# A change to a kernel

A Trainium2 kernel in raw Bass. Each change is traced through the code before it is run; then its result is given, and at the end why.

## The inputs

From the reference program:

~~~python
kernel_name = 'mk_vit_tower_d1_tok_img768_r4_be7ed4'
~~~

The reference program's inputs, by name, type and shape:

~~~text
x: float32 [64, 224, 224, 3]
L0_tok_W: float32 [768, 192]
L0_tok_b: float32 [192]
L0_attn_Wq: float32 [192, 192]
L0_attn_Wk: float32 [192, 192]
L0_attn_Wv: float32 [192, 192]
L0_attn_Wproj: float32 [192, 192]
L0_ffn_Wr: float32 [192, 8]
L0_ffn_w1: float32 [8, 192, 768]
L0_ffn_w3: float32 [8, 192, 768]
L0_ffn_w2: float32 [8, 768, 192]
L0_ffn_s1: float32 [192, 768]
L0_ffn_s3: float32 [192, 768]
L0_ffn_s2: float32 [768, 192]
~~~

## The kernel

This version passes the check below. Parts that the changes do not touch are left out, as marked.

~~~python
from contextlib import ExitStack
import numpy as np
import concourse.bass as bass
from concourse import mybir
ALU = mybir.AluOpType
ACT = mybir.ActivationFunctionType
AX = mybir.AxisListType
F32 = mybir.dt.float32
F16 = mybir.dt.float16
U32 = mybir.dt.uint32
I32 = mybir.dt.int32
B, GRID, PATCH = 64, 14, 16
S = GRID * GRID
N = B * S
D, NH, HD = 192, 12, 16
DP = PATCH * PATCH * 3
KP = DP // 128
TP = S // 2
UT = 4 * TP
UNITS = N // UT
PER = N // 128
E, INNER = 8, 768
MI = INNER // 128
CAP = -(-N * 2 * 5 // (E * 4))
SLOTS = E * CAP
EU = CAP // UT
KD = D // 2
# ... lines 28 to 31 left out
QK_SCALE = 2.0 ** 5
QW = 64
# ... lines 34 to 38 left out
FAR = S - NEAR
HELD = 64
# ... lines 41 to 49 left out
class Tally:
    def __init__(self):
        self.base, self.n = 0, 0
    def step(self, ins, sem):
        self.n += 1
        ins.then_inc(sem, 1)
# ... lines 56 to 64 left out
LN1T, QK, VV, YT, PROJ, X2T, ROUTE, TOK = (
# ... lines 66 to 79 left out
NB = 2
PAIRS = 2 * NH // 2
LAG = 4
ST = 512
SHARED = -(-N // ST)
TAIL = N - (SHARED - 1) * ST
XT = 128
XR = CAP // 8 - 3 * XT
XU = 3 * XT + XR
XUNITS = E * CAP // XU
XR16 = -(-XR // 16) * 16
SPARE = 3 * XT + XR16
def fills(kind, u, pos):
    def jobs(kind, before=99):
        return sum(1 for p in TURNS[kind] if p % NB == pos % NB and p < before)
    count = sum(jobs(k) for k in KINDS[:KINDS.index(kind)]) + jobs(kind, pos) + 1
    if kind == "mid":
        return count + (u - 1) * jobs("mid")
    return count + ((MIDS - 1) * jobs("mid") if KINDS.index(kind) > KINDS.index("mid") else 0)
# ... lines 99 to 103 left out
    return (kind in ("first", "mid", "late", "last"), kind in ("pro", "first", "mid", "late"),
            kind in ("mid", "late", "last", "end"), kind in ("pre", "pro", "first", "mid"))
# ... lines 106 to 128 left out
def over(ap, shape):
    while ap.ndim < len(shape):
        ap = ap.unsqueeze(1)
    return ap.to_broadcast(shape)
# ... lines 133 to 145 left out
    if kind in ("pro", "first"):
        return 1
    return prior + 2 if ahead else prior + 2 - slot
def attention(nc, dram):
    with ExitStack() as ctx:
        def sb(name, shape, dt=F32):
            return ctx.enter_context(nc.sbuf_tensor(name, shape, dt))
        def sem(name):
            return ctx.enter_context(nc.semaphore(name))
        def ps(name):
            return ctx.enter_context(nc.psum_tensor(name, [128, 512], F32))
# ... lines 157 to 159 left out
        w_qkv = sb("w_qkv", [KD, 2 * 3 * D])
        w_proj = sb("w_proj", [KD, 2 * D])
        w_route = sb("w_route", [128, 2 * E])
        rope = sb("rope", [128, 2 * 2 * (HD // 2)])
        ident = sb("ident", [128, 128])
        causal = sb("causal", [128, MASKED])
        zeros = sb("zeros", [128, SPARE * D // 128])
        h_new = [sb(f"h_new{s}", [128, 4, D]) for s in range(2)]
        h = [sb(f"h{s}", [128, 4, D]) for s in range(2)]
# ... lines 169 to 176 stand in the diff
        v = [sb(f"v{s}", [128, 4, NH, VW]) for s in range(2)]
        v_held = [sb(f"v_held{s}", [128, 2, 2, NH * VW]) for s in range(2)]
        x_pair = sb("x_pair", [128, 4, 2, PACKED])
        weights = sb("weights", [128, 4, 2, PACKED])
        x_product = sb("x_product", [128, 2, PACKED])
        recip = sb("recip", [128, 2, PACKED])
        den = sb("den", [128, 2, 2 * NH])
        y = sb("y", [128, 4, NH, HD])
        y_t = sb("y_t", [KD, 2 * UT + PAD])
# ... lines 186 to 194 left out
        bank = [ps(f"bank{b}") for b in range(NB)]
        score = [ctx.enter_context(nc.psum_tensor(f"score{b}", [128, 2, 512], F32)) for b in range(2)]
        y_sum = [ps(f"y_sum{b}") for b in range(2)]
        consts_in, zeroed, zero_set = sem("consts_in"), sem("zeroed"), sem("zero_set")
        patches_in = [sem(f"patches_in{s}") for s in range(2)]
        full = [sem(f"bank_full{b}") for b in range(NB)]
        free = [sem(f"bank_free{b}") for b in range(NB)]
        names = ("normed_ready roped scored copied_out gelued crossed multiplied_x inverted weighted floored attended "
                 "y_ready qk_rotated qk_hi spread_ready rstd_ready x2_ready vector_steps presets spacer biased h_kept x2t_spacer")
        (normed_ready, roped, scored, copied_out, gelued, crossed, multiplied_x, inverted, weighted, floored, attended,
         y_ready, qk_rotated, qk_hi, spread_ready, rstd_ready, x2_ready, vec, presets, spacer, biased, h_kept, x2t_spacer) = (
             map(sem, names.split()))
        rows_out = [sem(f"rows_out{s}") for s in range(2)]
        x2t_out = [sem(f"x2t_out{s}") for s in range(2)]
        logits_out = [sem(f"logits_out{s}") for s in range(2)]
        qk_turned = [[sem(f"qk_turned{i}{s}") for s in range(2)] for i in range(2)]
        held_in = [sem(f"held_in{s}") for s in range(2)]
# ... lines 212 to 215 left out
        def _(sp):
            for s in range(2):
                sp.dma_start(patches[s][:, 0:KP * UT], dram["patches"][s * 128:(s + 1) * 128, :]).then_inc(patches_in[s], 16)
            for dst, src in constants:
                sp.dma_start(dst[:], dram[src]).then_inc(consts_in, 16)
            def turn(kind, u, prior, slot):
                prev = 1 - slot
                pairs, has_next, has_prev, has_tokens = parts_of(kind)
# ... lines 224 to 228 left out
                if has_next:
# ... lines 230 to 232 left out
                    for pos in VV:
                        sp.wait_ge(free[pos % NB], fills(kind, u, pos))
                        sp.sem_inc(x2t_spacer, 1)
                    for b in range(2):
                        held = v_held[prev][HELD * b:HELD * b + HELD, :, b, :]
                        part = v[prev][0:HELD].rearrange("p (i b) h d -> p i b (h d)", b=2)[:, :, b, :]
                        sp.dma_start(held, part).then_inc(held_in[prev], 16)
# ... lines 240 to 259 left out
                if has_prev:
                    for pos in X2T:
                        sp.wait_ge(free[pos % NB], fills(kind, u, pos))
# ... lines 263 to 266 left out
                    sp.wait_ge(free[pos % NB], fills(kind, u, pos))
                    sp.sem_inc(x2t_spacer, 1)
                    sp.dma_start(dram["logits"][:, bass.ds((u - 1) * UT, UT)], logits[prev][:]).then_inc(logits_out[prev], 16)
# ... lines 270 to 275 left out
        def _(act):
# ... lines 277 to 280 left out
            act.dma_start(dram["table"].rearrange("(v s) c -> v (s c)", s=XU), dram["empty_table"]).then_inc(zeroed, 16)
            def turn(kind, u, prior, slot):
                prev = 1 - slot
                pairs, has_next, has_prev, has_tokens = parts_of(kind)
                def copy_out(pos, dst, rows, cols=UT):
                    act.wait_ge(full[pos % NB], fills(kind, u, pos))
                    nc.scalar.copy(dst, bank[pos % NB][0:rows, 0:cols]).then_inc(free[pos % NB], 1)
                def copy_scores(u, n, opens):
                    pair = PAIRS * u + n
                    act.wait_ge(scored, pair + 1)
                    if not opens:
                        act.wait_ge(weighted, pair - 3)
                    nc.scalar.activation(x_pair[:, n % 4], score[n % 2][:, :, 0:PACKED], ACT.Copy,
                                         scale=QK_SCALE ** -2).then_inc(copied_out, 1)
                for n in range(PAIRS):
                    if pairs and n < PAIRS - 1:
# ... lines 297 to 302 stand in the diff
                        if kind != "first" or n >= 4:
# ... lines 304 to 312 stand in the diff
                    if n in (3, 4) and has_next:
                        for t in range(2 * n - 6, 2 * n - 4):
                            copy_out(QK[t], qk_raw[:, t, :], 128, 2 * D)
                    if n in (4, 5) and has_next:
# ... lines 317 to 319 left out
                        act.wait_ge(full[pos % NB], fills(kind, u, pos))
# ... lines 321 to 324 left out
                        last.then_inc(free[pos % NB], 1)
# ... lines 326 to 328 left out
                    if n in (6, 7) and has_next:
                        if kind != "pro":
                            act.wait_ge(qk_turned[n - 6][slot], 32 * turned_uses(kind, u, prior, slot, False))
                        for t in range(2 * n - 12, 2 * n - 10):
                            act.wait_ge(qk_rotated, 4 * u + 5 + t)
                            for a, parts in ((0, slice(0, 3, 2)), (1, slice(0, 2))):
                                src = rotated[:, t, a * NH:(a + 1) * NH, :].unsqueeze(2).to_broadcast([128, NH, 2, HD])
                                nc.scalar.copy(heads_of(qk[:, t], a)[:, :, parts, :], src).then_inc(qk_hi, 1)
# ... lines 337 to 351 left out
        def _(dve):
            chain = Tally()
            def step(ins):
                chain.step(ins, vec)
            def settle():
                dve.wait_ge(vec, chain.value)
# ... lines 358 to 362 left out
            for s in range(2):
                nc.vector.memset(v[s][:], 1.0).then_inc(presets, 1)
                nc.vector.memset(v_held[s][:], 0.0).then_inc(presets, 1)
                nc.vector.memset(patches[s][:, KP * UT:KP * UT + PAD], 0.0).then_inc(presets, 1)
# ... lines 367 to 377 left out
            tables = rope[:].rearrange("p (a c f) -> p a c f", a=2, c=2)
# ... lines 379 to 389 left out
            def norm(which, nth, src, dst, ready):
                dve.wait_ge(rstd_ready, nth)
                for t in range(4):
                    nc.vector.tensor_scalar(dst[:, t, :], src[:, t, :], moments[:, which, t, 0:1],
                                            rstd[:, which, t:t + 1], ALU.subtract, ALU.mult).then_inc(ready, 1)
            def multiply_x(u, n):
                dve.wait_ge(copied_out, PAIRS * u + n + 1)
                nc.vector.scalar_tensor_tensor(x_product[:, n % 2], x_pair[:, n % 4, 0], SCORE_SCALE / 2,
                                               x_pair[:, n % 4, 1], ALU.mult, ALU.mult).then_inc(multiplied_x, 1)
            def weigh(u, n):
                dve.wait_ge(crossed, PAIRS * u + n + 1)
                dve.wait_ge(inverted, PAIRS * u + n + 1)
                nc.vector.tensor_tensor(weights[:, n % 4], weights[:, n % 4], over(recip[:, n % 2], [128, 2, PACKED]),
                                        ALU.mult).then_inc(weighted, 1)
            def floor(u, n):
                dve.wait_ge(weighted, PAIRS * u + n + 1)
                masked = weights[:, n % 4, :, 0:MASKED]
                nc.vector.scalar_tensor_tensor(masked, masked, FLOOR, over(causal[:], [128, 2, MASKED]),
                                               ALU.max, ALU.mult).then_inc(floored, 1)
            def outputs(u, image):
# ... lines 410 to 416 left out
                nc.vector.tensor_tensor(out, sums[:, :, 0:HD], den[:, 1, :].unsqueeze(2).to_broadcast([128, 2 * NH, HD]),
                                        ALU.mult).then_inc(y_ready, 1)
            def turn(kind, u, prior, slot):
                prev = 1 - slot
                pairs, has_next, has_prev, has_tokens = parts_of(kind)
                def out_of(jobs):
                    for pos in jobs[-NB:]:
                        dve.wait_ge(free[pos % NB], fills(kind, u, pos))
                for n in range(PAIRS):
                    if pairs:
                        pair = PAIRS * u + n
                        if n < PAIRS - 1:
                            if kind != "first" or n >= 1:
                                dve.wait_ge(inverted, pair)
                            multiply_x(u, n + 1)
                        elif has_next:
                            dve.wait_ge(inverted, pair)
# ... lines 434 to 438 left out
                    if pairs:
                        dve.wait_ge(multiplied_x, pair + 1)
                        if kind != "first" or n >= 2:
                            dve.wait_ge(weighted, pair - 1)
# ... lines 443 to 445 left out
                    if n == 0 and has_prev:
                        floor(u - 1, PAIRS - 1)
                    if n == 0 and has_next:
                        norm(0, token_root(u - 1), h_new[prev], normed, normed_ready)
# ... lines 450 to 471 stand in the diff
                        for t in range(2 * n - 12, 2 * n - 10):
                            dve.wait_ge(qk_hi, 8 * u + 8 + 2 * t + 2)
                            lo = qk[:, t, :, HD:HD + NH * QW].rearrange("p a (h x) -> p a h x", h=NH)[:, :, :, 0:HD]
                            hi = qk[:, t].rearrange("p a x -> p (a x)")[:, 0:2 * NH * QW]\
                                .rearrange("p (a h x) -> p a h x", a=2, h=NH)[:, :, :, 0:HD]
                            src = rotated[:, t].rearrange("p (a h) d -> p a h d", a=2)
                            nc.vector.tensor_tensor(lo, src, hi, ALU.subtract).then_inc(roped, 1)
                    if n == 5 and has_prev:
                        dve.wait_ge(rows_out[prev], 64 * prior + 64)
                        dve.wait_ge(h_kept, u)
                        for k, pos in enumerate(PROJ):
                            dve.wait_ge(full[pos % NB], fills(kind, u, pos))
                            new, old = (x[prev][:, 2 * k:2 * k + 2, :].rearrange("p t d -> p (t d)") for x in (h2, h))
                            nc.vector.tensor_tensor(new, bank[pos % NB][:, 0:2 * D], old, ALU.add)\
                              .then_inc(free[pos % NB], 1)
# ... lines 487 to 492 left out
                    if n == 11 and has_tokens:
                        dve.wait_ge(free[TOK[-1] % NB], fills(kind, u, TOK[-1]))
# ... lines 495 to 502 left out
        def _(pool):
# ... lines 504 to 516 left out
            def turn(kind, u, prior, slot):
                pairs, has_next, has_prev, has_tokens = parts_of(kind)
# ... lines 519 to 527 left out
        def _(pe):
# ... lines 529 to 534 left out
            def turn(kind, u, prior, slot):
                prev = 1 - slot
                pairs, has_next, has_prev, has_tokens = parts_of(kind)
# ... lines 538 to 643 left out
            def attend(kind, u, n, v, held):
# ... lines 645 to 649 left out
                for c, head in enumerate((at, at + 1)):
# ... lines 651 to 653 left out
                    far = v[0:FAR, 2 * image + 1].rearrange("p h d -> p (h d)")
# ... lines 655 to 663 left out
class RouteTensors:
    def __init__(self, ctx, nc):
        def sb(name, shape, dt=F32):
            return ctx.enter_context(nc.sbuf_tensor(name, shape, dt))
# ... lines 668 to 670 left out
        self.top, self.norm, self.best, self.w1, self.w2 = (
            sb(n, [128, PER]) for n in ("top", "norm", "best", "w1", "w2"))
        self.before = sb("before", [128, 128])
# ... lines 674 to 685 left out
        self.total, self.offset = (ctx.enter_context(nc.psum_tensor(n, [128, 512], F32)) for n in ("total", "offset"))
        (self.logits_in, self.bits_in, self.consts_in, self.entry_in, self.shifted, self.powered, self.vec, self.keyed,
         self.keys_out, self.keys_in, self.compared, self.totalled, self.settled, self.level_out, self.levels_in,
         self.enlarged, self.ranked, self.summed, self.placed, self.spacer) = (
            ctx.enter_context(nc.semaphore(n)) for n in (
# ... lines 691 to 698 left out
class RouteSteps:
    def __init__(self, nc, dve, R):
        self.nc, self.dve, self.R = nc, dve, R
    def step(self, ins):
        self.R.chain.step(ins, self.R.vec)
        self.dve.wait_ge(self.R.vec, self.R.chain.value)
# ... lines 705 to 717 left out
def choices(nc, dram, slot_of, entry, T, R):
    with nc.Block() as block:
# ... lines 720 to 738 left out
        def _(pool):
            n = 0
            pool.wait_ge(T.weights_hi, 3)
            for raw, hi, lo, last in lower_parts(T, 0):
                nc.gpsimd.tensor_scalar(raw, raw, WEIGHT_SCALE, None, ALU.mult).then_inc(R.enlarged, 1)
                pool.wait_ge(R.enlarged, n + 1)
                ins = nc.gpsimd.tensor_tensor(lo, raw, hi, ALU.subtract).then_inc(R.enlarged, 1)
# ... lines 746 to 750 left out
        def _(dve):
            S = RouteSteps(nc, dve, R)
            step, tt, ts, fold = S.step, S.tt, S.ts, S.fold
# ... lines 754 to 766 left out
            nc.vector.tensor_tensor(probs[:], probs[:], per_token(R.top), ALU.subtract).then_inc(R.shifted, 1)
# ... lines 768 to 784 left out
            nc.vector.scalar_tensor_tensor(key[:], scratch[:], -1.0, key[:], ALU.add, ALU.add).then_inc(R.keyed, 1)
            dve.wait_ge(R.entry_in, 16)
            shares = entry[:].bitcast(F32).rearrange("p (t c x) -> p t c x", c=2, x=2)
            for c, share in enumerate((w1, w2)):
                ts(shares[:, :, c, 1], share[:], 1.0 / (HIDDEN_SCALE * WEIGHT_SCALE), ALU.mult)
            for s in range(SERIAL):
                search_and_place(nc, dve, R, slot_of, s)
        @block.tensor
        def _(pe):
            pe.wait_ge(R.consts_in, 16 * len(ROUTE_CONSTANTS))
            for s in range(SERIAL):
# ... lines 796 to 801 stand in the diff
    if 1 <= s <= SEARCHED:
        pe.wait_ge(R.compared, min(TRIALS * s, TRIALS * ROUNDS + 1))
        nc.tensor.matmul(R.total[:, 0:TRIALS], R.same[:], R.count[:], start=True, stop=True).then_inc(R.totalled, 1)
    if s in (PLACING + 1, PLACING + 3):
        n = (s - PLACING) // 2
        pe.wait_ge(R.ranked, n + 1)
        nc.tensor.matmul(R.offset[:, n * E:n * E + E], R.before[:], R.running[:, :, PER - 1], start=True, stop=True)\
          .then_inc(R.summed, 1)
def search_and_place(nc, dve, R, slot_of, s):
    S = RouteSteps(nc, dve, R)
    step, tt, ts, fold = S.step, S.tt, S.ts, S.fold
# ... lines 813 to 816 left out
    def ranks(src):
        flat = [x[:].rearrange("p e t -> p (e t)") for x in (running, R.carry, src)]
        nc.vector.tensor_tensor_scan(flat[0], flat[1], flat[2], 0.0, ALU.mult, ALU.add).then_inc(R.ranked, 1)
    def slots_of(c, choice):
# ... lines 821 to 823 left out
        nc.vector.tensor_scalar(slots[:, :, c], R.best[:], float(SLOTS), None, ALU.add).then_inc(R.placed, 1)
        dve.wait_ge(R.placed, c + 1)
# ... lines 826 to 870 left out
WHOLE = tuple((t * 128, 128) for t in range(ST // 128))
SHORT = tuple((t * 128, 128) for t in range(TAIL // 128))
ROUTED = tuple((t * XT, XT) for t in range(3)) + ((3 * XT, XR),)
MOVED = (XT, XT, XT, XR16)
assert TAIL == 256 and SHARED % 2 == 1 and XUNITS == 8 * E and ROUTED[-1][0] + XR == XU
def columns_of(tiles):
    return tiles[-1][0] + tiles[-1][1]
class FfnTensors:
    pass
def ffn_weights(ctx, nc):
    def sb(name, shape, dt=F32):
        return ctx.enter_context(nc.sbuf_tensor(f"ffn_{name}", shape, dt))
    T = FfnTensors()
    T.raw = [sb(f"raw{n}", [128, 2 * INNER]) for n in (1, 3)] + [sb("raw2", [128, MI * D])]
    T.w_hi = [[sb(f"w{n}_hi{s}", [128, 2 * INNER], F16) for n in (1, 3)] + [sb(f"w2_hi{s}", [128, MI * D], F16)]
              for s in range(2)]
    T.w_lo = [[sb(f"w{n}_lo{s}", [128, 2 * INNER], F16) for n in (1, 3)] + [sb(f"w2_lo{s}", [128, MI * D], F16)]
              for s in range(2)]
# ... lines 889 to 895 stand in the diff
    T.near_hi, T.near_lo, T.far, T.far_again = ([T.tokens[s][:, k, :] for s in range(2)] for k in range(4))
    T.silu = sb("silu", [128, 2, ST])
    T.hidden = sb("hidden", [128, 2, ST])
    T.hidden_hi = [sb(f"hidden_hi{s}", [128, MI, ST], F16) for s in range(2)]
    T.hidden_lo = [sb(f"hidden_lo{s}", [128, MI, ST], F16) for s in range(2)]
# ... lines 901 to 906 stand in the diff
def load_weights(sp, dram, T, e):
    for dst, src in zip(T.raw, ("w1", "w3", "w2")):
        sp.dma_start(dst[:], dram[src][bass.ds(e * 128, 128), :]).then_inc(T.raw_in, 16)
def weights_hi(nc, T, ws, mats=(0, 1, 2)):
    for n in mats:
        nc.scalar.activation(T.w_hi[ws][n][:], T.raw[n][:], ACT.Copy, scale=WEIGHT_SCALE).then_inc(T.weights_hi, 1)
def lower_parts(T, ws, mats=(0, 1, 2)):
    near, far, whole = slice(0, INNER), slice(INNER, 2 * INNER), slice(0, MI * D)
    parts_of_mat = ((near, far), (near, far), (whole,))
    for n in mats:
        parts = parts_of_mat[n]
        for part in parts:
            yield T.raw[n][:, part], T.w_hi[ws][n][:, part], T.w_lo[ws][n][:, part], part is parts[-1]
def weights_lo(nc, T, ws, mats=(0, 1, 2)):
    for raw, hi, lo, last in lower_parts(T, ws, mats):
        ins = nc.vector.scalar_tensor_tensor(lo, raw, WEIGHT_SCALE, hi, ALU.mult, ALU.subtract)
        if last:
            ins.then_inc(T.weights_lo, 1)
def tokens_hi(nc, T, slot, near, far, n):
    nc.scalar.activation(T.near_hi[slot][:, 0:n], near, ACT.Copy, scale=TOKEN_SCALE).then_inc(T.tokens_hi, 1)
    nc.scalar.activation(T.far_again[slot][D - 128:128, 0:n], far[D - 128:128], ACT.Copy, scale=TOKEN_SCALE)
    nc.scalar.activation(T.far[slot][:, 0:n], far, ACT.Copy, scale=TOKEN_SCALE).then_inc(T.tokens_hi, 1)
def tokens_lo(nc, dve, T, g, slot, near, far, n):
    dve.wait_ge(T.tokens_hi, 2 * g + 2)
    nc.vector.scalar_tensor_tensor(T.near_lo[slot][:, 0:n], near, TOKEN_SCALE, T.near_hi[slot][:, 0:n],
# ... lines 932 to 963 stand in the diff
            pe.wait_ge(T.out_used, 2 * g + n + 1)
        at, rows = tiles[t]
        out = T.out[n][0:rows, c * D:(c + 1) * D]
        hi, lo = T.hidden_hi[slot][:, m, at:at + rows], T.hidden_lo[slot][:, m, at:at + rows]
        nc.tensor.matmul(out, hi, w_hi[:, m, :], start=(m == 0), stop=False)
        nc.tensor.matmul(out, hi, w_lo[:, m, :], start=False, stop=False)
        last = nc.tensor.matmul(out, lo, w_hi[:, m, :], start=False, stop=(m == MI - 1))
# ... lines 971 to 983 stand in the diff
        if m == split_at:
# ... lines 985 to 998 stand in the diff
            lo(m - 1)
        if m == split_at:
            split()
        if m % 2 and behind_pair is not None:
            behind_pair(m // 2)
    lo(MI - 1)
def shared_units(eng, unit):
    for g in range(ROUTING):
        unit(g, g // 2, g % 2, WHOLE)
    with eng.Fori(0, (SHARED - 2 - ROUTING) // 2) as j:
        unit(2 * j + ROUTING, j + ROUTING // 2, 1, WHOLE)
        unit(2 * j + ROUTING + 1, j + ROUTING // 2 + 1, 0, WHOLE)
    unit(SHARED - 2, (SHARED - 3) // 2, 1, WHOLE)
    unit(SHARED - 1, (SHARED - 1) // 2, 0, SHORT)
def expert_units(eng, unit):
    def expert(e, ws):
        for i in range(8):
            unit(e, ws, 8 * e + i, 4 * e + i // 2, i)
    expert(0, 1)
    with eng.Fori(0, (E - 2) // 2) as pair:
        expert(2 * pair + 1, 0)
        expert(2 * pair + 2, 1)
    expert(E - 1, 0)
def opening(e, i):
    return isinstance(e, int) and e == 0 and i == 0
def closing(e, i, last):
    return isinstance(e, int) and e == E - 1 and i >= last
def ffn(nc, dram, T, R, slot_of, entry):
    with ExitStack() as ctx:
        def sb(name, shape, dt=F32):
# ... lines 1029 to 1035 stand in the diff
        rows = [sb(f"tokens{s}", [128, 4, D]) for s in range(2)]
        done = [sb(f"done{s}", [128, 4, D]) for s in range(2)]
        ids = [sb(f"ids{i}", [128, 4, 2], U32) for i in range(8)]
        split_rows = [sb(f"split_rows{s}", [128, 4, 4 * 128], F16) for s in range(2)]
# ... lines 1040 to 1046 stand in the diff
        block = ctx.enter_context(nc.Block())
        def shared_rows(ap, g, tiles):
            return ap[bass.ds(g * ST, columns_of(tiles)), :].rearrange("(t p) d -> p t d", p=128)
        @block.sync
        def _(sp):
            def unit(g, half, slot, tiles):
                n = columns_of(tiles)
                sp.wait_ge(T.tokens_lo, 2 * g + 2)
                sp.sem_inc(load_spacer, 1)
                sp.dma_start(x_t[slot][:, :, 0:n], columns(dram["x2_t"], g * ST, n)).then_inc(xt_in[slot], 16)
                sp.wait_ge(T.out_used, 2 * g)
                sp.sem_inc(load_spacer, 1)
                sp.dma_start(base[slot][:, 0:len(tiles), :], shared_rows(dram["h2"], g, tiles))\
                  .then_inc(base_in[slot], 16)
                if isinstance(g, int) and g == 0:
                    sp.wait_ge(T.weights_lo, 3)
                    load_weights(sp, dram, T, 0)
            shared_units(sp, unit)
            def load_ids(v, i):
                for at, width in ((0, 3), (3, 1)):
                    part = dram["table"][bass.ds(v * XU + at * XT, width * (XT if at == 0 else XR)), :]
                    height = XT if at == 0 else XR
                    sp.dma_start(ids[i][0:height, at:at + width, :], part.rearrange("(p t) c -> p t c", t=width))\
# ... lines 1070 to 1077 stand in the diff
                sp.wait_ge(split_lo, v + 1)
                sp.sem_inc(load_spacer, 1)
                sp.wait_ge(T.gated, 2 * MI * (SHARED + v - 1))
                sp.sem_inc(load_spacer, 1)
                for t, height in enumerate(MOVED):
# ... lines 1083 to 1099 left out
        def _(pool):
            pool.wait_ge(R.settled, 1)
            pool.dma_start(dram["level"], R.level[:]).then_inc(R.level_out, 16)
            pool.wait_ge(R.level_out, 16)
            each = dram["level"].rearrange("(e c) x -> c e x", c=CHUNKS)[0:1]
            pool.dma_start(R.levels[:], each.to_broadcast([128, E, 2])).then_inc(R.levels_in, 16)
# ... lines 1106 to 1119 stand in the diff
                pool.sem_inc(spacer, 1)
                for t, height in enumerate(MOVED):
                    nc.gpsimd.indirect_dma_start(
                        out=rows[slot][0:height, t, :], out_offset=None, in_=dram["x2"][:, :],
                        in_offset=bass.IndirectOffsetOnAxis(ap=ids[i][0:height, t, 0:1], axis=0),
                        bounds_check=N + SPARE - 1, oob_is_err=False).then_inc(rows_in[slot], 16)
            def scatter(v, i):
                slot = i % 2
                pool.wait_ge(T.out_used, 2 * (SHARED + v) + 4)
                pool.sem_inc(spacer, 1)
                for t, height in enumerate(MOVED):
                    nc.gpsimd.indirect_dma_start(
# ... lines 1132 to 1134 left out
                        compute_op=ALU.add).then_inc(scattered[slot], 16)
# ... lines 1136 to 1141 left out
            def routed(e, ws, v, half, i):
# ... lines 1143 to 1146 left out
                if opening(e, 0) and i == 1:
                    for s in range(2):
                        pool.wait_ge(sums_out[s], 16 * (SHARED // 2 + 2 - s))
# ... lines 1150 to 1156 left out
            pool.wait_ge(scattered[0], 64 * XUNITS // 2)
            pool.sem_inc(spacer, 1)
            scatter(XUNITS - 1, 7)
            pool.wait_ge(scattered[1], 64 * XUNITS // 2)
        @block.tensor
        def _(pe):
# ... lines 1163 to 1189 stand in the diff
                act.wait_ge(T.out_used, 2 * g + 4)
                act.dma_start(shared_rows(dram["out"], g, tiles), sums[slot][:, 0:len(tiles), :])\
                   .then_inc(sums_out[slot], 16)
            def split_shared(half, slot, n):
                act.wait_ge(xt_in[slot], 16 * half + 16)
                tokens_hi(nc, T, slot, x_t[slot][:, 0, 0:n], x_t[slot][:, 1, 0:n], n)
            def split(half, slot, first):
                act.wait_ge(rows_in[1 - slot], 64 * half + 64)
                if not first:
                    act.wait_ge(tokens_in[slot], 64 * half)
                src, out = rows[1 - slot], split_rows[slot]
                nc.scalar.activation(out[:, :, 0:128], src[:, :, 0:128], ACT.Copy, scale=TOKEN_SCALE).then_inc(split_hi, 1)
                nc.scalar.activation(out[:].rearrange("p t (b x) -> p t b x", x=64)[:, :, 4:8:3, :],
                                     src[:, :, 128:D].unsqueeze(2).to_broadcast([128, 4, 2, 64]), ACT.Copy,
                                     scale=TOKEN_SCALE).then_inc(split_hi, 1)
# ... lines 1205 to 1219 left out
            def unit(g, half, slot, tiles):
                def split_next():
                    if tiles is SHORT:
                        split(0, 1, True)
                    elif isinstance(g, int) and g == SHARED - 2:
# ... lines 1225 to 1231 stand in the diff
                    act.wait_ge(T.raw_in, 96)
                    weights_hi(nc, T, 1)
            shared_units(act, unit)
            def routed(e, ws, v, half, i):
                g = SHARED + v
# ... lines 1237 to 1243 stand in the diff
                if opening(e, i):
                    store(g - 1, 0, SHORT)
                else:
                    put(v - 1, half - (1 - i % 2), e if i else e - 1, (i - 1) % 8, opening(e, 0) and i in (1, 2))
            expert_units(act, routed)
            put(XUNITS - 1, XUNITS // 2 - 1, E - 1, 7, False)
            for s in range(2):
                act.wait_ge(sums_out[s], 16 * (SHARED // 2 + 2 - s))
        @block.vector
        def _(dve):
# ... lines 1254 to 1265 left out
            def split(v, slot):
                dve.wait_ge(split_hi, 2 * v + 2)
                src, out = rows[1 - slot], split_rows[slot]
                nc.vector.scalar_tensor_tensor(out[:, :, 128:256], src[:, :, 0:128], TOKEN_SCALE, out[:, :, 0:128],
                                               ALU.mult, ALU.subtract)
                nc.vector.scalar_tensor_tensor(out[:, :, 320:384], src[:, :, 128:D], TOKEN_SCALE, out[:, :, 256:320],
                                               ALU.mult, ALU.subtract).then_inc(split_lo, 1)
            def add(g, half, slot, tiles):
# ... lines 1274 to 1276 left out
                for n in range(2):
                    dve.wait_ge(T.out_full, 2 * g + n + 1)
                    nc.vector.scalar_tensor_tensor(
# ... lines 1280 to 1282 left out
                        ALU.mult, ALU.add).then_inc(T.out_used, 1)
            split_shared(0, 0, ST)
            def unit(g, half, slot, tiles):
                def split_next():
                    if tiles is SHORT:
                        split(0, 1)
                    elif isinstance(g, int) and g == SHARED - 2:
                        split_shared(g + 1, 0, TAIL)
                    else:
# ... lines 1292 to 1298 stand in the diff
                if isinstance(g, int) and g == SHARED - 2:
                    dve.wait_ge(T.weights_hi, 6)
                    weights_lo(nc, T, 1)
            shared_units(dve, unit)
            def routed(e, ws, v, half, i):
                g = SHARED + v
# ... lines 1305 to 1311 stand in the diff
                if opening(e, i):
                    add(g - 1, SHARED // 2, 0, SHORT)
            expert_units(dve, routed)
def build(nc, dram):
    with (nc.sbuf_tensor("slot_of", [128, PER * 2], U32) as slot_of,
          nc.sbuf_tensor("entry", [128, PER * 2 * 2], U32) as entry):
        attention(nc, dram)
        with ExitStack() as ctx:
# ... lines 1320 to 1323 left out
def rope_table():
# ... lines 1325 to 1327 left out
    table = np.stack([np.cos(angle), np.sin(angle)], 1).astype(np.float32) * np.float32(QK_SCALE)
# ... lines 1329 to 1340 left out
def layout(x, L0_tok_W, L0_tok_b, L0_attn_Wq, L0_attn_Wk, L0_attn_Wv, L0_attn_Wproj, L0_ffn_Wr, L0_ffn_w1, L0_ffn_w3,
           L0_ffn_w2, L0_ffn_s1, L0_ffn_s3, L0_ffn_s2):
    p = x.reshape(UNITS, 2, GRID, PATCH, GRID, PATCH * 3).transpose(0, 3, 5, 1, 2, 4).reshape(UNITS, KP, 128, UT)
    split = np.arange(D).reshape(NH, HD // 2, 2).transpose(0, 2, 1).reshape(-1)
# ... lines 1345 to 1371 left out
def kernel(**inputs):
# ... lines 1373 to 1376 left out
    dram = {n: nc.dram_tensor("in_" + n, a.shape, mybir.dt.from_np(a.dtype), kind="ExternalInput").ap()
            for n, a in arrays.items()}
    for n, shape, dt in (("h2", (N, D), F32), ("x2", (N + SPARE, D), F32), ("x2_t", (2 * 128, N), F32),
                         ("table", ((XUNITS + 2) * XU, 2), U32), ("logits", (E, N), F32), ("keys", (E, N), F32),
                         ("level", (128, 2), I32)):
        dram[n] = nc.dram_tensor("dram_" + n, shape, dt, kind="Internal").ap()
    dram["out"] = nc.dram_tensor("out_rows", (N + SPARE, D), F32, kind="ExternalOutput").ap()
# ... lines 1384 to 1386 left out
~~~

## The check

Each version is built for the chip and then run in the instruction-level simulator with its race detector on. The run must end, and the outputs must be finite and agree with the reference within bounds. A version can fail by a data race, a semaphore race, a deadlock, NaN or inf, wrong values, a read of memory that it has not written, or a refusal by the build. The simulator fills memory that was never written with NaN and refuses most reads of bytes that still belong to an earlier tile.

## Change 1, to the kernel above

~~~diff
--- before.py
+++ after.py
@@ -169,8 +169,8 @@
         normed = sb("normed", [128, 4, D])
         normed_t = sb("normed_t", [KD, 2 * UT + PAD])
         qk_raw = sb("qk_raw", [128, 4, 2 * D])
-        by_cos = [sb(f"by_cos{s}", [128, 2 * NH, 2, HD // 2]) for s in range(2)]
-        by_sin = [sb(f"by_sin{s}", [128, 2 * NH, 2, HD // 2]) for s in range(2)]
+        by_cos = sb("by_cos", [128, 2, 2 * NH, 2, HD // 2])
+        by_sin = sb("by_sin", [128, 2, 2 * NH, 2, HD // 2])
         rotated = sb("rotated", [128, 4, 2 * NH, HD])
         qk = sb("qk", [128, 4, 2, NH * QW + HD], F16)
         qk_t = [sb(f"qk_t{s}", [128, NH * QKU + PAD], F16) for s in range(2)]
@@ -297,6 +297,9 @@
                         copy_scores(u, n + 1, kind == "first" and n < 3)
                     if n == PAIRS - 1 and has_next:
                         copy_scores(u + 1, 0, kind == "pro")
+                    if n == 3 and has_next:
+                        for k, pos in enumerate(LN1T):
+                            copy_out(pos, normed_t[:, k * UT:(k + 1) * UT], KD)
                     if pairs:
                         pair = PAIRS * u + n
                         act.wait_ge(copied_out, pair + 1)
@@ -304,9 +307,6 @@
                             act.wait_ge(attended, pair - 3)
                         nc.scalar.activation(weights[:, n % 4], x_pair[:, n % 4], ACT.Gelu, scale=SCORE_SCALE)\
                           .then_inc(gelued, 1)
-                    if n == 3 and has_next:
-                        for k, pos in enumerate(LN1T):
-                            copy_out(pos, normed_t[:, k * UT:(k + 1) * UT], KD)
                     if n in (2, 3, 7, 8) and has_tokens:
                         k = (2, 3, 7, 8).index(n)
                         copy_out(TOK[k], h_new[slot][:, k, :], 128, D)
@@ -450,22 +450,19 @@
                     if n == 1 and has_prev:
                         outputs(u - 1, 1)
                     if n in (3, 4) and has_next:
-                        shape = [128, 2 * NH, 2, HD // 2]
+                        t = 2 * (n - 3)
                         for i in range(2):
-                            t = 2 * (n - 3) + i
-                            dve.wait_ge(free[QK[t] % NB], fills(kind, u, QK[t]))
-                            src = qk_raw[:, t, :].rearrange("p (h c f) -> p h c f", h=2 * NH, c=2)
-                            if i == 0:
-                                settle()
-                            step(nc.vector.tensor_tensor(by_cos[i][:], src, over(tables[:, i, 0, :], shape), ALU.mult))
-                            step(nc.vector.tensor_tensor(by_sin[i][:], src, over(tables[:, i, 1, :], shape), ALU.mult))
+                            dve.wait_ge(free[QK[t + i] % NB], fills(kind, u, QK[t + i]))
                         settle()
-                        for i in range(2):
-                            t = 2 * (n - 3) + i
-                            step(nc.vector.tensor_tensor(rotated[:, t, :, 0:HD // 2], by_cos[i][:, :, 0, :],
-                                                         by_sin[i][:, :, 1, :], ALU.subtract))
-                            step(nc.vector.tensor_tensor(rotated[:, t, :, HD // 2:HD], by_cos[i][:, :, 1, :],
-                                                         by_sin[i][:, :, 0, :], ALU.add))
+                        src = qk_raw[:, t:t + 2, :].rearrange("p i (g f) -> p i g f", f=HD // 2)
+                        for c, out in enumerate((by_cos, by_sin)):
+                            table = tables[:, :, c, :].unsqueeze(2).to_broadcast([128, 2, 4 * NH, HD // 2])
+                            step(nc.vector.tensor_tensor(out[:].rearrange("p i h c f -> p i (h c) f"), src, table, ALU.mult))
+                        settle()
+                        step(nc.vector.tensor_tensor(rotated[:, t:t + 2, :, 0:HD // 2], by_cos[:, :, :, 0, :],
+                                                     by_sin[:, :, :, 1, :], ALU.subtract))
+                        step(nc.vector.tensor_tensor(rotated[:, t:t + 2, :, HD // 2:HD], by_cos[:, :, :, 1, :],
+                                                     by_sin[:, :, :, 0, :], ALU.add))
                         settle()
                         dve.sem_inc(qk_rotated, 2)
                     if n in (6, 7) and has_next:
@@ -796,6 +793,7 @@
                 add_counts(nc, pe, R, s)
 SEARCHED = ROUNDS + 1
 PLACING = SEARCHED + 2
+FLYING = 3
 ROUTING = 5
 assert SERIAL + 3 * ROUTING >= PLACING + 6 and ROUTING % 2 == 1 and (SHARED - 2 - ROUTING) % 2 == 0
 def add_counts(nc, pe, R, s):
@@ -889,7 +887,7 @@
     T.raw_in, T.weights_hi, T.weights_lo = (
         ctx.enter_context(nc.semaphore(n)) for n in ("raw_in", "weights_hi", "weights_lo"))
     return T
-def ffn_units(ctx, nc, T):
+def ffn_units(ctx, nc, T, R):
     def sb(name, shape, dt=F32):
         return ctx.enter_context(nc.sbuf_tensor(f"ffn_{name}", shape, dt))
     T.tokens = [sb(f"tokens{s}", [128, 4, ST], F16) for s in range(2)]
@@ -901,6 +899,8 @@
     T.gate, T.up, T.out = (
         [ctx.enter_context(nc.psum_tensor(f"ffn_{name}{b}", [128, 512], F32)) for b in range(2)]
         for name in ("gate", "up", "out"))
+    T.gate.append(R.total)
+    T.up.append(R.offset)
     (T.gated, T.silued, T.multiplied, T.hi_ready, T.lo_ready, T.out_full, T.out_used, T.tokens_hi, T.tokens_lo) = (
         ctx.enter_context(nc.semaphore(n)) for n in (
             "gated", "silued", "multiplied", "hi_ready", "lo_ready", "out_full", "out_used", "tokens_hi", "tokens_lo"))
@@ -932,32 +932,37 @@
                                    ALU.mult, ALU.subtract).then_inc(T.tokens_lo, 1)
     low = T.far[slot][D - 128:128, 0:n]
     nc.vector.scalar_tensor_tensor(low, far, TOKEN_SCALE, low, ALU.mult, ALU.subtract).then_inc(T.tokens_lo, 1)
-def tensor_pair(nc, pe, T, g, slot, ws, n, pair):
+def units_group(g):
+    return 2 if isinstance(g, int) and g < ROUTING else 3
+def tensor_group(nc, pe, T, g, slot, ws, n, part, group):
+    chunks = range(group * part, group * part + group)
+    after_pairs = group == 3 and isinstance(g, int) and g == ROUTING
     near_hi, near_lo, far, far_again = (x[slot][:, 0:n] for x in (T.near_hi, T.near_lo, T.far, T.far_again))
     top, low = slice(0, D - 128), slice(D - 128, 128)
-    for m in (2 * pair, 2 * pair + 1):
-        pe.wait_ge(T.multiplied, MI * g + m + 1)
+    for m in chunks:
+        pe.wait_ge(T.multiplied, MI * g + m + 3 - (2 if after_pairs and m < 2 else group))
         near = slice(m * 128, (m + 1) * 128)
         beyond = slice(INNER + m * 128, INNER + (m + 1) * 128)
-        for out, hi, lo in ((T.gate[m % 2], T.w_hi[ws][0], T.w_lo[ws][0]), (T.up[m % 2], T.w_hi[ws][1], T.w_lo[ws][1])):
+        for out, hi, lo in ((T.gate[m % group], T.w_hi[ws][0], T.w_lo[ws][0]),
+                            (T.up[m % group], T.w_hi[ws][1], T.w_lo[ws][1])):
             out = out[:, 0:n]
             nc.tensor.matmul(out, hi[:, near], near_hi, start=True, stop=False)
             nc.tensor.matmul(out, hi[:, near], near_lo, start=False, stop=False)
             nc.tensor.matmul(out, lo[:, near], near_hi, start=False, stop=False)
             nc.tensor.matmul(out, hi[:, beyond], far, start=False, stop=False)
-    for m in (2 * pair, 2 * pair + 1):
+    for m in chunks:
         beyond = slice(INNER + m * 128, INNER + (m + 1) * 128)
-        nc.tensor.matmul(T.gate[m % 2][:, 0:n], T.w_lo[ws][0][top, beyond], far[top], start=False, stop=True)\
+        nc.tensor.matmul(T.gate[m % group][:, 0:n], T.w_lo[ws][0][top, beyond], far[top], start=False, stop=True)\
           .then_inc(T.gated, 1)
-        nc.tensor.matmul(T.up[m % 2][:, 0:n], T.w_lo[ws][1][low, beyond], far_again[low], start=False, stop=True)\
+        nc.tensor.matmul(T.up[m % group][:, 0:n], T.w_lo[ws][1][low, beyond], far_again[low], start=False, stop=True)\
           .then_inc(T.gated, 1)
-def tensor_out(nc, pe, T, g, slot, ws, tiles, third):
-    if third == 0:
+def tensor_out(nc, pe, T, g, slot, ws, tiles, part, parts):
+    if part == 0:
         pe.wait_ge(T.lo_ready, MI * g + MI + 2)
     w_hi, w_lo = (w[ws][2][:].rearrange("p (m n) -> p m n", m=MI) for w in (T.w_hi, T.w_lo))
     per = len(tiles) // 2
-    share = len(tiles) * MI // 3
-    for k in range(third * share, (third + 1) * share):
+    share = len(tiles) * MI // parts
+    for k in range(part * share, (part + 1) * share):
         t, m = divmod(k, MI)
         n, c = divmod(t, per)
         if m == 0 and c == 0:
@@ -971,13 +976,16 @@
         if m == MI - 1 and c == per - 1:
             last.then_inc(T.out_full, 1)
 def scalar_unit(nc, act, T, g, slot, n, split, split_at):
+    group = units_group(g)
     def hi(m):
         act.wait_ge(T.multiplied, MI * g + m + 3)
         nc.scalar.copy(T.hidden_hi[slot][:, m, 0:n], T.hidden[:, m % 2, 0:n]).then_inc(T.hi_ready, 1)
+    if split_at is None:
+        split()
     for m in range(MI):
         act.wait_ge(T.gated, 2 * (MI * g + m + 1))
         act.wait_ge(T.multiplied, MI * g + m + 1)
-        nc.scalar.activation(T.silu[:, m % 2, 0:n], T.gate[m % 2][:, 0:n], ACT.Silu,
+        nc.scalar.activation(T.silu[:, m % 2, 0:n], T.gate[m % group][:, 0:n], ACT.Silu,
                              scale=1.0 / (TOKEN_SCALE * WEIGHT_SCALE)).then_inc(T.silued, 1)
         if m:
             hi(m - 1)
@@ -985,14 +993,17 @@
             split()
     hi(MI - 1)
 def vector_unit(nc, dve, T, g, slot, n, split, split_at, behind_pair=None):
+    group = units_group(g)
     def lo(m):
         dve.wait_ge(T.hi_ready, MI * g + m + 1)
         nc.vector.tensor_tensor(T.hidden_lo[slot][:, m, 0:n], T.hidden[:, m % 2, 0:n], T.hidden_hi[slot][:, m, 0:n],
                                 ALU.subtract).then_inc(T.lo_ready, 1)
+    if split_at is None:
+        split()
     for m in range(MI):
         dve.wait_ge(T.silued, MI * g + m + 1)
         dve.wait_ge(T.lo_ready, MI * g + m + 1)
-        nc.vector.scalar_tensor_tensor(T.hidden[:, m % 2, 0:n], T.up[m % 2][:, 0:n],
+        nc.vector.scalar_tensor_tensor(T.hidden[:, m % 2, 0:n], T.up[m % group][:, 0:n],
                                        HIDDEN_SCALE / (TOKEN_SCALE * WEIGHT_SCALE), T.silu[:, m % 2, 0:n],
                                        ALU.mult, ALU.mult).then_inc(T.multiplied, 1)
         if m:
@@ -1029,7 +1040,7 @@
             return ctx.enter_context(nc.sbuf_tensor(name, shape, dt))
         def sem(name):
             return ctx.enter_context(nc.semaphore(name))
-        ffn_units(ctx, nc, T)
+        ffn_units(ctx, nc, T, R)
         x_t = [sb(f"x_t{s}", [128, 2, ST]) for s in range(2)]
         base = [sb(f"base{s}", [128, 4, D]) for s in range(2)]
         sums = [sb(f"sums{s}", [128, 4, D]) for s in range(2)]
@@ -1040,7 +1051,7 @@
         xt_in, base_in, sums_out, rows_in, scattered, tokens_in = (
             [sem(f"{n}{s}") for s in range(2)] for n in (
                 "xt_in", "base_in", "sums_out", "rows_in", "scattered", "routed_in"))
-        dispatched = [sem(f"dispatched{k}") for k in range(2)]
+        dispatched = [sem(f"dispatched{k}") for k in range(FLYING)]
         ids_in = [sem(f"ids_in{i}") for i in range(8)]
         pads_in, blanked, split_hi, split_lo, spacer, load_spacer = map(sem, (
             "pads_in", "blanked", "split_hi", "split_lo", "pool_spacer", "load_spacer"))
@@ -1070,8 +1081,8 @@
                       .then_inc(ids_in[i], 16)
             for i in range(8):
                 sp.dma_start(ids[i][XR:XR16, 3, :], dram["pads"]).then_inc(pads_in, 16)
-            for k in range(2):
-                sp.wait_ge(dispatched[k], 16 * PER)
+            for k in range(FLYING):
+                sp.wait_ge(dispatched[k], 16 * len(range(k, 2 * PER, FLYING)))
             for i in range(4):
                 load_ids(i, i)
             def turn_split(v, slot):
@@ -1106,14 +1117,14 @@
             pool.wait_ge(R.placed, 2)
             pool.sem_inc(spacer, 1)
             for n in range(2 * PER):
-                if n >= 2:
-                    pool.wait_ge(dispatched[n % 2], 16 * (n // 2))
+                if n >= FLYING:
+                    pool.wait_ge(dispatched[n % FLYING], 16 * (n // FLYING))
                     pool.sem_inc(spacer, 1)
                 nc.gpsimd.indirect_dma_start(
                     out=dram["table"][:, :],
                     out_offset=bass.IndirectOffsetOnAxis(ap=slot_of[:, n:n + 1], axis=0),
                     in_=entry[:, 2 * n:2 * n + 2], in_offset=None, bounds_check=SLOTS - 1, oob_is_err=False)\
-                  .then_inc(dispatched[n % 2], 16)
+                  .then_inc(dispatched[n % FLYING], 16)
             def gather(uses, i):
                 slot = i % 2
                 pool.wait_ge(ids_in[i], 32 * uses + 32)
@@ -1163,27 +1174,29 @@
             pe.wait_ge(R.consts_in, 16 * len(ROUTE_CONSTANTS))
             def unit(g, half, slot, tiles):
                 pe.wait_ge(T.tokens_lo, 2 * g + 6)
-                for part in range(3):
-                    tensor_pair(nc, pe, T, g, slot, 0, columns_of(tiles), part)
+                if isinstance(g, int) and g == ROUTING:
+                    pe.wait_ge(R.placed, 2)
+                group = units_group(g)
+                for part in range(MI // group):
+                    tensor_group(nc, pe, T, g, slot, 0, columns_of(tiles), part, group)
                     if isinstance(g, int) and g < ROUTING:
                         add_counts(nc, pe, R, SERIAL + 3 * g + part)
                     if not (isinstance(g, int) and g == 0):
-                        tensor_out(nc, pe, T, g - 1, 1 - slot, 0, WHOLE, part)
+                        tensor_out(nc, pe, T, g - 1, 1 - slot, 0, WHOLE, part, MI // group)
             shared_units(pe, unit)
             def routed(e, ws, v, half, i):
                 g = SHARED + v
                 if i == 0:
                     pe.wait_ge(T.weights_lo, 3 * e + 6)
                 pe.wait_ge(tokens_in[1 - i % 2], 64 * half + 64)
-                for part in range(3):
-                    tensor_pair(nc, pe, T, g, 1 - i % 2, ws, XU, part)
+                for part in range(2):
+                    tensor_group(nc, pe, T, g, 1 - i % 2, ws, XU, part, 3)
                     if opening(e, i):
-                        tensor_out(nc, pe, T, g - 1, 0, 0, SHORT, part)
+                        tensor_out(nc, pe, T, g - 1, 0, 0, SHORT, part, 2)
                     else:
-                        tensor_out(nc, pe, T, g - 1, i % 2, 1 - ws if i == 0 else ws, ROUTED, part)
+                        tensor_out(nc, pe, T, g - 1, i % 2, 1 - ws if i == 0 else ws, ROUTED, part, 2)
             expert_units(pe, routed)
-            for part in range(3):
-                tensor_out(nc, pe, T, SHARED + XUNITS - 1, 0, 0, ROUTED, part)
+            tensor_out(nc, pe, T, SHARED + XUNITS - 1, 0, 0, ROUTED, 0, 1)
         @block.scalar
         def _(act):
             def store(g, slot, tiles):
@@ -1225,7 +1238,7 @@
                         split_shared(half + 1, 0, TAIL)
                     else:
                         split_shared(half + slot, 1 - slot, ST)
-                scalar_unit(nc, act, T, g, slot, columns_of(tiles), split_next, 1 if tiles is SHORT else 3)
+                scalar_unit(nc, act, T, g, slot, columns_of(tiles), split_next, None if tiles is SHORT else 2 if units_group(g) == 3 else 3)
                 if not (isinstance(g, int) and g == 0):
                     store(g - 1, 1 - slot, WHOLE)
                 if isinstance(g, int) and g == SHARED - 2:
@@ -1237,7 +1250,7 @@
                 def split_next():
                     if not closing(e, i, 7):
                         split(half + i % 2, i % 2, opening(e, i))
-                scalar_unit(nc, act, T, g, 1 - i % 2, XU, split_next, 1)
+                scalar_unit(nc, act, T, g, 1 - i % 2, XU, split_next, None)
                 if i in (1, 2, 3) and not closing(e, i, 0):
                     act.wait_ge(T.raw_in, 48 * e + 144)
                     weights_hi(nc, T, 1 - ws, (i - 1,))
@@ -1292,7 +1305,8 @@
                         split_shared(g + 1, 1 - slot, ST)
                 def behind_pair(part):
                     search_and_place(nc, dve, R, slot_of, SERIAL + 3 * g + part)
-                vector_unit(nc, dve, T, g, slot, columns_of(tiles), split_next, 1 if tiles is SHORT else 3,
+                vector_unit(nc, dve, T, g, slot, columns_of(tiles), split_next,
+                            None if tiles is SHORT else 2 if units_group(g) == 3 else 3,
                             behind_pair if isinstance(g, int) and g < ROUTING else None)
                 if not (isinstance(g, int) and g == 0):
                     add(g - 1, half - (1 - slot), 1 - slot, WHOLE)
@@ -1305,7 +1319,7 @@
                 def split_next():
                     if not closing(e, i, 7):
                         split(v + 1, i % 2)
-                vector_unit(nc, dve, T, g, 1 - i % 2, XU, split_next, 1)
+                vector_unit(nc, dve, T, g, 1 - i % 2, XU, split_next, None)
                 if i in (1, 2, 3) and not closing(e, i, 0):
                     dve.wait_ge(T.weights_hi, 3 * e + 6 + i)
                     weights_lo(nc, T, 1 - ws, (i - 1,))
~~~

### Trace

1. The diff, hunk by hunk.
- by_cos and by_sin become one [128, 2, 24, 2, 8] tensor each.
- ACT turn: the two LN1T `copy_out` calls at n == 3 move ahead of the Gelu.
- DVE rope: 4 multiplies become 2, and 4 subtract/add become 2, over token pairs t:t+2.
- New constant FLYING = 3; `dispatched` goes from 2 to 3 semaphores, touching SP and Pool.
- `ffn_units` takes R; `T.gate.append(R.total)` and `T.up.append(R.offset)` give third banks.
- `units_group`, `tensor_group` and `tensor_out` get groups of 2 or 3 chunks with new `multiplied` waits.
- `scalar_unit` and `vector_unit` read gate/up[m % group]; split_at is None, 2 or 3.
- PE unit: a wait on R.placed for g == ROUTING; routed units run in 2 parts; the final out runs in 1 part.

2. Rope shapes. `src` is qk_raw[:, t:t+2, :] as [128, 2, 48, 8], since 2*D = 384 = 48*8. The table, from tables [128, 2, 2, 8] at c, becomes [128, 2, 1, 8] and broadcasts to [128, 2, 48, 8]. The output merges (h c) to 48 contiguous groups of 8. At n = 3, t = 0; at n = 4, t = 2. The old code used tables[:, i] for token t = 2(n-3)+i, and the new one indexes the same i by its dim. The free waits for both QK jobs stand before `settle()`, and a second `settle()` stands between products and combinations. Operands are SBUF F32 with three free dims. This hunk keeps its values and order.

3. The moved LN1T copy. It waits `full[pos % NB]` from PE and writes normed_t. Could it close a cycle, if PE needs the Gelu of pair 3 before those transposes? The PE turn is left out, so this cannot be settled from print. The printed DVE norm for that turn runs at n == 0, which feeds the transposes early.

4. Dispatch. PER = 12544/128 = 98, so there are 196 scatters. At n = 3 Pool waits dispatched[0] >= 16, at n = 4 dispatched[1] >= 16, at n = 195 (195 % 3 = 0) dispatched[0] >= 16*65, where exactly 65 earlier ones exist. SP waits 16*66, 16*65, 16*65, and `len(range(k, 2 * PER, FLYING))` gives those. Each semaphore has one DMA in flight at a time, so counts cannot mix.

5. Meaning of `multiplied`. `hi(m)` waits MI*g+m+3 for chunk m of unit g, so the value is the number of finished multiplies plus 2. MI = 6. For group 2, PE waits 6g+m+1, i.e. 6g+m-1 multiplies, so chunk m-2 is finished: right for banks reused every 2 chunks. For group 3 the wait is 6g+m, so chunk m-3 is finished: right for banks reused every 3.

6. The transition between groupings. Units 0 to 4 use group 2, so unit 4 leaves chunk 4 in gate[0]/up[0] and chunk 5 in gate[1]/up[1]. Unit 5 is the first with group 3. Its m = 0 overwrites bank 0, needing chunk 4 of unit 4 read: 29 multiplies, value 31. Its m = 1 needs 30 multiplies, value 32. `after_pairs` is meant to supply 6g+m+1 = 31 and 32. Its condition is `isinstance(g, int) and g == ROUTING`.
Is g ever the Python integer 5? `shared_units` calls `for g in range(ROUTING)`, giving integers 0..4. Then `with eng.Fori(0, (SHARED - 2 - ROUTING) // 2) as j:` calls `unit(2 * j + ROUTING, ...)`. SHARED = 25, so the loop has 9 trips and j is the engine's loop value, not an int. The integer calls after it are g = 23 and 24. Thus `after_pairs` is False in every trace, and `pe.wait_ge(R.placed, 2)` is never emitted either.

7. Waits actually met by PE at j = 0, g = 5. First tokens_lo >= 16. Then m = 0: multiplied >= 30; m = 1: >= 31; m = 2: >= 32. Value 30 means 28 multiplies, through chunk 3 of unit 4. PE already waited for 30 in unit 4 at m = 5 (24+5+1), so m = 0 adds nothing.
Could tokens_lo cover chunk 4? Unit 5's split happens in unit 4 with split_at 3: ACT splits after silu 3 and hi(2), DVE after multiply 3 and lo(2). Both lie before chunk 4's reads. So no.
Could `tensor_out` of unit 3, run in PE's unit 4, cover it? Its lo_ready wait, 6*3+6+2 = 26, concerns unit 3, and out_used at most 2*3+1+1 = 8 concerns unit 2's add. No.
Could `add_counts(SERIAL + 3*4 + 2)` cover it? The assert makes that step at least PLACING+5, while the waits sit at 1..SEARCHED, PLACING+1 and PLACING+3. It emits none.

8. The accesses that collide. ACT's Silu reads gate[0] for chunk 4 of unit 4, DVE's multiply reads up[0], and PE's `start=True` matmul of unit 5, m = 0 writes gate[0] and then up[0]. Only PE's own queue position separates them, after 24 matmuls of tensor_out, which is time and not order. The same holds for m = 1: value 31 proves chunk 4 finished, not chunk 5, while gate[1]/up[1] still hold chunk 5. The Trainium skill's PSUM page says two engines on one bank and quadrant need a semaphore between them; the collision is not arbitrated. This is a missing ordering on every schedule.

9. The third banks. m = 2 of unit 5 writes R.total, then R.offset, after value 32, i.e. multiply 5 of unit 4. DVE's `behind_pair(2)` of unit 4 follows that multiply, and earlier PE offset matmuls are read by search steps. Whether the last steps still read R.offset is in left-out lines; the guard meant for it, R.placed, is absent.

10. Later trips. Within group 3, unit 6 m = 0 waits 36, i.e. 34 multiplies, so chunk 3 of unit 5 (index 33) is read: sound. In group 3, chunks 3..5 need at most 6g+5, while chunks 0..2 are already gated, so there is no cycle. tensor_out shares: WHOLE 24/2 = 12, SHORT 12/2 = 6, final 24/1 = 24, all complete. An early split (None) writes split_rows, not tokens; SP's gated wait still guards the token slot. For split_at 2, gated of unit g, m = 0 follows all PE reads of unit g-1. These parts close.

11. Weighing. Building meets no illegal operand in the printed lines, and no deadlock is shown. The attention changes hold. The fault is in the first Fori trip: the transition guard is dead code, so PE overwrites gate and up banks with no edge from ACT's and DVE's reads. Actual values might survive by timing, but the race detector should report the unordered PSUM access first. The forecast is a data race.

Verdict before the run: it fails with a data race (chance of passing: 5 in 100).

### Result

The version failed with a data race.

~~~text
PsumBankConflict: PSUM bank conflict (core 0): PE WRITE(ffn_gate0) and the earlier Activation READ(ffn_gate0) both use PSUM bank 2, partitions 0-31, and nothing orders them: the earlier instruction is Activation instruction #1748 and engine PE is only synchronized with Activation instructions through #1747.
Prior Instruction I-34362 : ACT Activation wait:S[multiplied]>=29 out=[dt.float32@ffn_silu_set:[[1024, 128], [1, 512]]] in=[dt.float32@ffn_gate0_set:[[512, 128], [1, 512]], 0, 0.000244140625, 0] func=ActivationFunctionType.Silu  update:S[silued]++1
Current Instruction I-28555 :  PE Matmult wait:S[multiplied]>=R[PE_tmp_28552] out=[dt.float32@ffn_gate0_set:[[512, 128], [1, 512]]] in=[dt.float16@ffn_tokens1_set:[[2048, 128], [1, 512]], dt.float16@ffn_w1_hi0_set:[[1536, 128], [1, 128]]] start_tensor_calc=True stop_tensor_calc=False tile_size=(128, 128) tile_position=(0, 0) 
~~~

## Trying a fix

Steps 6 to 8 found this: Activation's `multiplied` >= 29 is 6*4+4+1, the Silu of chunk 4, unit 4, reading `ffn_gate0`; PE's register wait belongs to looped unit 5. Peeling units 5 and 6 gives `g == ROUTING` an integer, emitting both guards and keeping loop parity.

~~~diff
--- before.py
+++ after.py
@@ -1015,9 +1015,9 @@
     lo(MI - 1)
 def shared_units(eng, unit):
-    for g in range(ROUTING):
+    for g in range(ROUTING + 2):
         unit(g, g // 2, g % 2, WHOLE)
-    with eng.Fori(0, (SHARED - 2 - ROUTING) // 2) as j:
-        unit(2 * j + ROUTING, j + ROUTING // 2, 1, WHOLE)
-        unit(2 * j + ROUTING + 1, j + ROUTING // 2 + 1, 0, WHOLE)
+    with eng.Fori(0, (SHARED - 4 - ROUTING) // 2) as j:
+        unit(2 * j + ROUTING + 2, j + ROUTING // 2 + 1, 1, WHOLE)
+        unit(2 * j + ROUTING + 3, j + ROUTING // 2 + 2, 0, WHOLE)
     unit(SHARED - 2, (SHARED - 3) // 2, 1, WHOLE)
     unit(SHARED - 1, (SHARED - 1) // 2, 0, SHORT)
~~~

Unit 5 now waits for `multiplied` 31, 32, 32: chunks 4 and 5 of unit 4 are read before their banks are rewritten. `R.placed` >= 2 likely covers the routing reads of `R.total` and `R.offset`. Eight loop trips cover units 7 to 22 with the same halves and slots on every engine. No wait needs later PE work. What remains is a fault hidden behind this one, in the routed units' early split or their left-out lines. Chance of passing: 85 in 100.

The patched version passed the check.

The run confirms that the peeled units build and pass with both guards emitted, though the patched version was not run on a chip. The patch cures the fault: PE really waits for the missing multiplies. It keeps the whole change and gives up one loop trip, its two units written out on each engine. That `R.placed` covers the reads of `R.total` and `R.offset` was a guess at left-out lines; no run tested that guard alone.

## Why change 1 failed

The deciding rule, in the message and in the Trainium skill's PSUM page, is that two engines on one bank and quadrant need ordering. That page says the chip does not arbitrate: an overlap gives an error and mostly wrong reads. By the code, a Silu late enough to miss the overlap could read the next unit's data instead. The harm depends on timing, and neither version was run on a chip.

Before the change every unit rotated two banks and waited for chunk m - 2, so no unit met a change of rotation.

The trace in hindsight. The forecast was right. Step 6 decided it by finding that g is never the integer 5, and step 7 by showing that the first chunk's wait covers only up to chunk 3 of unit 4. The message confirms the gate half of the pair in step 8. The conflicts on `up[0]` and on chunk 5's banks are not named by the message; the same waits cure them.

Step 3 left the PE order open because those lines are omitted; the patched version keeps the moved copy, so the simulator met no deadlock there. Step 9 left open whether `R.offset` is still read, also on omitted lines; the guard it found absent, `pe.wait_ge(R.placed, 2)`, is emitted in the patched version.

To carry over. When a change puts an extra wait behind `isinstance(g, int) and g == ...` for the unit where PSUM bank rotation changes, check that the loop driver really calls that unit with a Python integer, then recount that unit's ordinary wait against the last reads under the old rotation.
